# A change to a kernel

A Trainium2 kernel in raw Bass. Each change is traced through the code before it is run; then its result is given, and at the end why.

## The inputs

From the reference program:

~~~python
kernel_name = 'mk_rec_standalone_d1_rec_r8_6c65bb'
~~~

The reference program's inputs, by name, type and shape:

~~~text
r_dense_x: float32 [512, 13]
r_cat_idx: int32 [512, 26]
L0_rec_emb_table: float32 [26, 12500, 128]
L0_rec_Wd1: float32 [13, 512]
L0_rec_bd1: float32 [512]
L0_rec_Wd2: float32 [512, 256]
L0_rec_bd2: float32 [256]
L0_rec_Wdf: float32 [256, 128]
L0_rec_bdf: float32 [128]
L0_rec_Wt1: float32 [479, 1024]
L0_rec_bt1: float32 [1024]
L0_rec_Wt2: float32 [1024, 1024]
L0_rec_bt2: float32 [1024]
L0_rec_Wt3: float32 [1024, 512]
L0_rec_bt3: float32 [512]
L0_rec_Wt4: float32 [512, 256]
L0_rec_bt4: float32 [256]
L0_rec_Wo: float32 [256, 1]
L0_rec_bo: float32 [1]
~~~

## The kernel

This version passes the check below. Lines that stand in the diff are not repeated here, as marked.

~~~python
import concourse.bass as bass
from concourse import mybir
from contextlib import ExitStack
F32 = mybir.dt.float32
F32R = mybir.dt.float32r
I32 = mybir.dt.int32
U32 = mybir.dt.uint32
ALU = mybir.AluOpType
ACT = mybir.ActivationFunctionType
P = 128
# ... lines 11 to 22 stand in the diff
ROUND = 8
ROUNDS = GROUPS // ROUND
# ... lines 25 to 36 stand in the diff
for _name, _n in (("bd1", 4), ("bd2", 2), ("bdf", 1), ("bt1", M1), ("bt2", M2), ("bt3", M3), ("bo", 1)):
    COLS[_name] = _at
    _at += _n
N_SMALL = _at
def at_least(engine, sem, n):
    if n > 0:
        engine.wait_ge(sem, n)
def build(nc, x_t, cat_idx, emb, small, rows4, wd1, wd2, wdf, wt1, wt2, wt3, wt4, out):
    ctx = ExitStack()
    with ctx:
        def sb(name, shape, dt=F32, where=ctx):
            return where.enter_context(nc.sbuf_tensor(name, shape, dt))
        def pb(name, shape, dt=F32):
# ... lines 50 to 56 stand in the diff
        w3l = sb("w3l", [P, M2, TOP[3]], F32R)
        w4 = sb("w4", [P, M3, TOP[4]])
        sm = sb("sm", [P, N_SMALL])
        b4_wo = sb("b4_wo", [P, 2, TOP[4]])
        rows = [sb(f"rows{h}", [P, N_CAT, E]) for h in range(2)]
        zt = sb("zt", [P, GROUPS, Q, 32])
        s_ij = sb("s_ij", [P, NZ, GROUPS])
        xb = sb("xb", [P, NZ + HALF, 32])
# ... lines 65 to 114 stand in the diff
        zt_act = sem("zt_act")
        zt_dve = sem("zt_dve")
        gram_ready = sem("gram_ready")
        ex_act = sem("ex_act")
        ex_dve = sem("ex_dve")
        xb_ready = sem("xb_ready")
        xp_ready = sem("xp_ready")
        pairs_ready = sem("pairs_ready")
# ... lines 123 to 129 stand in the diff
        raw_ready = sem("raw_ready")
        turned = sem("turned")
        relu_act = sem("relu_act")
        relu_dve = sem("relu_dve")
        a3_ready = sem("a3_ready")
        l4_ready = sem("l4_ready")
        z4_ready = sem("z4_ready")
# ... lines 137 to 153 stand in the diff
            dst = s_ij[32 * q:32 * q + NZ, :, ROUND * r:ROUND * (r + 1)].rearrange("p j (k g) -> p k g j", k=2)
            return copy(dst, src)
        def evacuate_features(copy, g):
            f0, nf = Z_GROUPS[g]
            return copy(zt[:, :, :, f0:f0 + nf].rearrange("p g q f -> p f q g"),
                        gp[:, g % 4, 0:nf * P].rearrange("p (f q g) -> p f q g", f=nf, q=Q))
        block = ctx.enter_context(nc.Block())
# ... lines 161 to 188 stand in the diff
            sp.wait_ge(out_done, 16 * TILES)
        @block.gpsimd
        def _(pool):
            pool.iota(base[:], pattern=[[0, TILES], [VOCAB, N_CAT]], base=0, channel_multiplier=0).then_inc(base_made, 1)
            pool.memset(ident[:], 0.0).then_inc(ident_made, 1)
            pool.wait_ge(ident_made, 1)
            pool.affine_select(out=ident[:], in_=ident[:], compare_op=ALU.not_equal, fill=1.0, base=0,
                               pattern=[[-1, P]], channel_multiplier=1).then_inc(ident_made, 1)
# ... lines 197 to 232 stand in the diff
                    pe.wait_ge(gathered[t % 2][g], 16 * Z_GROUPS[g][1] * (t // 2 + 1))
                    if g >= 4 and g % 2 == 0:
# ... lines 235 to 276 stand in the diff
                pe.matmul(o, ah[:, k, :], wl[:, k, cols], start=False, stop=False)
                between()
                last = pe.matmul(o, ah[:, k, :], wh[:, k, cols], start=False, stop=(k == n - 1))
                if k < n - 1:
                    between()
# ... lines 282 to 412 stand in the diff
            ve.tensor_scalar(idx_clip[:], idx[:], float(-VOCAB), float(VOCAB - 1), ALU.max, ALU.min).then_inc(idx_step, 1)
# ... lines 414 to 438 stand in the diff
                               dense_t[:, t * P:(t + 1) * P].rearrange("p (q g) -> p q g", q=Q)).then_inc(zt_dve, 1)
# ... lines 440 to 450 stand in the diff
                ve.transpose(xb[:, NZ:NZ + HALF, :].rearrange("p j i -> p (j i)"), s_ij[:, 0:HALF, :].rearrange("p j g -> p (j g)")).then_inc(xb_ready, 1)
                ve.wait_ge(xb_ready, 2 * (t + 1))
# ... lines 453 to 497 stand in the diff
        for d in range(1, HALF + 1):
            lo, hi = sorted((i, (i + d) % NZ))
            rows.append(lo * (2 * NZ - lo - 1) // 2 + hi - lo - 1)
    return rows
def kernel(**inputs):
    import numpy as np
    import concourse.bacc as bacc
    from concourse.bass_utils import run_bass_kernel_spmd as run
    a = {k.replace("L0_rec_", ""): np.asarray(v) for k, v in inputs.items()}
    small = np.concatenate([np.broadcast_to(a[n], (P, 1)) if n == "bo" else a[n].reshape(-1, P).T for n in COLS], axis=1)
    order = pair_rows() + list(range(PAIRS, PAIRS + E))
    laid_out = {
        "x_t": a["r_dense_x"].T, "cat_idx": a["r_cat_idx"], "emb": a["emb_table"], "small": small,
        "rows4": np.concatenate([a["bt4"].reshape(1, -1), a["Wo"].reshape(1, -1)], axis=1), "wd1": a["Wd1"], "wd2": a["Wd2"], "wdf": a["Wdf"],
        "wt1": a["Wt1"][order], "wt2": a["Wt2"], "wt3": a["Wt3"], "wt4": a["Wt4"],
    }
    nc = bacc.Bacc("TRN2", target_bir_lowering=False, num_devices=1)
    arrays, args = {}, []
    for name, x in laid_out.items():
        x = np.ascontiguousarray(x)
        arrays[f"in_{name}"] = x
        args.append(nc.dram_tensor(f"in_{name}", x.shape, mybir.dt.from_np(x.dtype), kind="ExternalInput").ap())
    args.append(nc.dram_tensor("out_0", (BATCH, 1), F32, kind="ExternalOutput").ap())
    build(nc, *args)
    r = run(nc, [arrays], core_ids=[0])
    return r.results[0]["out_0"]
~~~

## The check

Each version is built for the chip and then run in the instruction-level simulator with its race detector on. The run must end, and the outputs must be finite and agree with the reference within bounds. A version can fail by a data race, a semaphore race, a deadlock, NaN or inf, wrong values, a read of memory that it has not written, or a refusal by the build. The simulator fills memory that was never written with NaN and refuses most reads of bytes that still belong to an earlier tile.

## Change 1, to the kernel above

~~~diff
--- before.py
+++ after.py
@@ -11,12 +11,16 @@
 N_CAT, N_CONT, E, VOCAB = 26, 13, 128, 12500
 BATCH = 512
 TILES = BATCH // P
+BOT = [N_CONT, 512, 256, E]
 NZ = N_CAT + 1
 HALF = NZ // 2
 PAIRS = NZ * HALF
 PAIR_CHUNKS = 3
 IC = NZ // PAIR_CHUNKS
 PC = IC * HALF
+TOP = [PAIRS + E, 1024, 1024, 512, 256]
+M1, M2, M3 = (n // P for n in TOP[1:4])
+HALF2 = TOP[2] // 2
 Q = 4
 GROUPS = P // Q
 GRAM_M = 32 * (Q - 1) + NZ
@@ -25,12 +29,7 @@
 ZG = 4
 Z_GROUPS = [(f, min(ZG, N_CAT - f)) for f in range(0, N_CAT, ZG)]
 NG = len(Z_GROUPS)
-BOT = [N_CONT, 512, 256, E]
-TOP = [PAIRS + E, 1024, 1024, 512, 256]
-M1, M2, M3 = (n // P for n in TOP[1:4])
-HALF2 = TOP[2] // 2
-FEATURE_SLOTS = 42
-STAGES = 4
+FEATURE_SLOTS = 28
 SPLIT_LOADS = M1 + M2 // 2
 COLS = {}
 _at = 0
@@ -50,7 +49,7 @@
             return ctx.enter_context(nc.psum_tensor(name, shape, dt))
         def sem(name):
             return ctx.enter_context(nc.semaphore(name))
-        w1 = sb("w1", [P, 4, TOP[1]])
+        w1 = sb("w1", [P, PAIR_CHUNKS, TOP[1]])
         w2h = sb("w2h", [P, M1, TOP[2]], F32R)
         w2l = sb("w2l", [P, M1, TOP[2]], F32R)
         w3h = sb("w3h", [P, M2, TOP[3]], F32R)
@@ -65,50 +64,61 @@
         xp = sb("xp", [P, NZ, HALF])
         xt = sb("xt", [P, PAIR_CHUNKS, P])
         dense_t = sb("dense_t", [P, BATCH])
+        pre = sb("pre", [P, M1, BATCH])
         ident = sb("ident", [P, P])
-        idx = sb("idx", [P, TILES, N_CAT], I32)
-        idx_neg = sb("idx_neg", [P, TILES, N_CAT], I32)
-        idx_clip = sb("idx_clip", [P, TILES, N_CAT], I32)
-        idx_wrap = sb("idx_wrap", [P, TILES, N_CAT], I32)
         row_of = sb("row_of", [P, TILES, N_CAT], I32)
-        base = sb("base", [P, TILES, N_CAT], I32)
         act = sb("act", [P, 4, P])
         a3 = sb("a3", [P, M3, P])
-        z4 = sb("z4", [P, 2, TOP[4]])
         logits = sb("logits", [P, TILES])
         probs = sb("probs", [P, TILES])
-        with ExitStack() as early:
-            xc = sb("xc", [N_CONT, BATCH], where=early)
-            wd1_sb = sb("wd1_sb", [N_CONT, BOT[1]], where=early)
-            wd2_sb = sb("wd2_sb", [P, 4, BOT[2]], where=early)
-            wdf_sb = sb("wdf_sb", [P, 2, BOT[3]], where=early)
-            h1 = sb("h1", [P, 4, BATCH], where=early)
-            h2 = sb("h2", [P, 2, BATCH], where=early)
-            stage01 = sb("stage01", [P, 1, 1024], where=early)
+        table_warm = sb("table_warm", [P, 1])
+        with ExitStack() as start:
+            w1d = sb("w1d", [P, TOP[1]], where=start)
+            wd2_sb = sb("wd2_sb", [P, 4, BOT[2]], where=start)
+            with ExitStack() as first:
+                wdf_sb = sb("wdf_sb", [P, 2, BOT[3]], where=first)
+                idx = sb("idx", [P, TILES, N_CAT], I32, where=first)
+                idx_clip = sb("idx_clip", [P, TILES, N_CAT], I32, where=first)
+                idx_neg = sb("idx_neg", [P, TILES, N_CAT], I32, where=first)
+                base = sb("base", [P, TILES, N_CAT], I32, where=first)
+            stage_a = sb("stage_a", [P, 1024], where=start)
+            stage_b = sb("stage_b", [P, 1024], where=start)
         a1h = sb("a1h", [P, M1, P], F32R)
         a1l = sb("a1l", [P, M1, P], F32R)
         a2h = sb("a2h", [P, M2, P], F32R)
         a2l = sb("a2l", [P, M2, P], F32R)
-        raw = sb("raw", [P, 2, HALF2])
-        stage = [rows[1][:, 8 * i:8 * i + 8, :].rearrange("p f e -> p (f e)") for i in range(3)]
-        stage += [stage01[:, i, :] for i in range(1)]
+        xc = act[:].rearrange("p a b -> p (a b)")[0:N_CONT, :]
+        wd1_sb = a3[:].rearrange("p a b -> p (a b)")[0:N_CONT, :]
+        h1 = pre[:, 0:4, :]
+        h2 = pre[:, 4:6, :]
+        raw = xb[:].rearrange("p j i -> p (j i)")[:, 0:2 * HALF2].rearrange("p (h n) -> p h n", h=2)
+        z4 = s_ij[:].rearrange("p j g -> p (j g)")[:, 0:2 * TOP[4]].rearrange("p (h n) -> p h n", h=2)
+        slots = [rows[1][:, 8 * i:8 * i + 8, :].rearrange("p f e -> p (f e)") for i in range(3)]
+        slots += [pre[:, 6:8, :].rearrange("p m n -> p (m n)"), stage_a[:], stage_b[:]]
+        SLOT = [0, 1, 2, 3, 0, 1, 2, 3, 5, 4, 5, 4]
+        IN_ROWS = 7
+        before = [max([j for j in range(n) if SLOT[j] == SLOT[n]], default=-1) for n in range(SPLIT_LOADS)]
         tp = pb("tp", [P, 2, 512])
         gp = pb("gp", [P, 4, 512])
         mp = pb("mp", [P, 2, 512])
         idx_in = sem("idx_in")
+        bottom_in = sem("bottom_in")
         small_in = sem("small_in")
-        bottom_in = sem("bottom_in")
         wd2_in = sem("wd2_in")
+        w1d_in = sem("w1d_in")
         w1_in = sem("w1_in")
         w4_in = sem("w4_in")
-        stage_in = [sem(f"stage_in{i}") for i in range(STAGES)]
+        rows4_in = sem("rows4_in")
+        slot_in = [sem(f"slot_in{i}") for i in range(len(slots))]
         base_made = sem("base_made")
         ident_made = sem("ident_made")
-        zt_zeroed = sem("zt_zeroed")
+        zeroed = sem("zeroed")
         idx_step = sem("idx_step")
         gathered = [[sem(f"gathered{h}_{g}") for g in range(NG)] for h in range(2)]
         bot_ready = sem("bot_ready")
         bot_out = sem("bot_out")
+        pre_ready = sem("pre_ready")
+        pre_out = sem("pre_out")
         w_hi = sem("w_hi")
         w_lo = sem("w_lo")
         ft_ready = sem("ft_ready")
@@ -123,7 +133,8 @@
         xt_ready = sem("xt_ready")
         l1_ready = sem("l1_ready")
         l1_out = sem("l1_out")
-        a_hi = sem("a_hi")
+        a1_hi = sem("a1_hi")
+        a2_hi = sem("a2_hi")
         a_lo = sem("a_lo")
         l2_ready = sem("l2_ready")
         l3_ready = sem("l3_ready")
@@ -137,17 +148,12 @@
         logits_ready = sem("logits_ready")
         probs_ready = sem("probs_ready")
         out_done = sem("out_done")
-        table = emb.rearrange("c v e -> (c v) e")
-        def stage_view(n):
-            return stage[n % STAGES]
-        def w_hi_of(n):
-            return w2h[:, n, :] if n < M1 else w3h[:, 2 * (n - M1):2 * (n - M1) + 2, :].rearrange("p k n -> p (k n)")
-        def w_lo_of(n):
-            return w2l[:, n, :] if n < M1 else w3l[:, 2 * (n - M1):2 * (n - M1) + 2, :].rearrange("p k n -> p (k n)")
+        def w_part(w2, w3, n):
+            return w2[:, n, :] if n < M1 else w3[:, 2 * (n - M1):2 * (n - M1) + 2, :].rearrange("p k n -> p (k n)")
         def bias(name, m):
             return sm[:, COLS[name] + m:COLS[name] + m + 1]
         def l1_bank(m):
-            return mp[:, m % 6, 0:P] if m % 6 < 2 else gp[:, m % 6 - 2, 0:P]
+            return gp[:, m % 5, 0:P] if m % 5 < 4 else mp[:, 0, 0:P]
         def extract(copy, r, q):
             b = 2 * (r % 2)
             src = gp[32 * q:32 * q + NZ, b:b + 2, 0:4 * Q * NZ].rearrange("p k (g c) -> p k g c", g=4)[:, :, :, NZ * q:NZ * (q + 1)]
@@ -161,28 +167,36 @@
         @block.sync
         def _(sp):
             sp.dma_start(idx[:], cat_idx.rearrange("(t p) c -> p t c", p=P)).then_inc(idx_in, 16)
+            sp.dma_start(wd1_sb[:], wd1).then_inc(bottom_in, 16)
             sp.dma_start(xc[:], x_t).then_inc(bottom_in, 16)
-            sp.dma_start(wd1_sb[:], wd1).then_inc(bottom_in, 16)
             sp.dma_start(sm[:], small).then_inc(small_in, 16)
             sp.dma_start(wd2_sb[:], wd2.rearrange("(k p) n -> p k n", p=P)).then_inc(wd2_in, 16)
             sp.dma_start(wdf_sb[:], wdf.rearrange("(k p) n -> p k n", p=P)).then_inc(wd2_in, 16)
-            sp.dma_start(b4_wo[:].rearrange("p a n -> p (a n)"),
-                         bass.AP(tensor=rows4.tensor, offset=rows4.offset, ap=[[0, P], [1, 2 * TOP[4]]])).then_inc(small_in, 16)
-            def load_stage(n):
-                at_least(sp, w_lo, n - STAGES + 1)
+            def load_to_split(n):
+                at_least(sp, w_lo, before[n] + 1)
+                if n == SLOT.index(4):
+                    sp.wait_ge(bot_out, 7)
+                    sp.wait_ge(idx_step, 4)
+                dst = slots[SLOT[n]]
                 if n < M1:
-                    src, dst = wt2[n * P:(n + 1) * P, :], stage_view(n)
+                    src = wt2[n * P:(n + 1) * P, :]
                 else:
                     k = 2 * (n - M1)
                     src = wt3[k * P:(k + 2) * P, :].rearrange("(k p) n -> p k n", p=P)
-                    dst = stage_view(n).rearrange("p (k n) -> p k n", k=2)
-                sp.dma_start(dst, src).then_inc(stage_in[n % STAGES], 16)
-            for n in range(SPLIT_LOADS):
-                load_stage(n)
+                    dst = dst.rearrange("p (k n) -> p k n", k=2)
+                sp.dma_start(dst, src).then_inc(slot_in[SLOT[n]], 16)
+            for n in range(4):
+                load_to_split(n)
+            sp.dma_start(w1d[:], wt1[PAIRS:PAIRS + E, :]).then_inc(w1d_in, 16)
+            for n in range(4, M1):
+                load_to_split(n)
             for c in range(PAIR_CHUNKS):
                 sp.dma_start(w1[0:PC, c, :], wt1[c * PC:(c + 1) * PC, :]).then_inc(w1_in, 16)
-            sp.dma_start(w1[:, 3, :], wt1[PAIRS:PAIRS + E, :]).then_inc(w1_in, 16)
             sp.dma_start(w4[:], wt4.rearrange("(k p) n -> p k n", p=P)).then_inc(w4_in, 16)
+            sp.dma_start(b4_wo[:].rearrange("p a n -> p (a n)"),
+                         bass.AP(tensor=rows4.tensor, offset=rows4.offset, ap=[[0, P], [1, 2 * TOP[4]]])).then_inc(rows4_in, 16)
+            for n in range(M1, SPLIT_LOADS):
+                load_to_split(n)
             for t in range(TILES):
                 sp.wait_ge(probs_ready, t + 1)
                 sp.dma_start(out[t * P:(t + 1) * P, :], probs[:, t:t + 1]).then_inc(out_done, 16)
@@ -197,36 +211,42 @@
             pool.wait_ge(idx_step, 4)
             for t in range(TILES):
                 if t == 1:
-                    pool.wait_ge(w_lo, SPLIT_LOADS)
+                    pool.wait_ge(w_lo, IN_ROWS)
                 at_least(pool, ft_ready, NG * (t - 1))
                 for g, (f0, nf) in enumerate(Z_GROUPS):
                     for f in range(f0, f0 + nf):
                         pool.indirect_dma_start(
-                            out=rows[t % 2][:, f, :], out_offset=None, in_=table,
+                            out=rows[t % 2][:, f, :], out_offset=None, in_=emb.rearrange("c v e -> (c v) e"),
                             in_offset=bass.IndirectOffsetOnAxis(ap=row_of[:, t, f:f + 1].bitcast(U32), axis=0),
                         ).then_inc(gathered[t % 2][g], 16)
         @block.tensor
         def _(pe):
-            pe.wait_ge(bottom_in, 32)
-            n = 0
-            for m in range(4):
-                at_least(pe, bot_out, n - 1)
-                pe.matmul(mp[:, n % 2, :], wd1_sb[:, m * P:(m + 1) * P], xc[:], start=True, stop=True).then_inc(bot_ready, 1)
-                n += 1
-            pe.wait_ge(wd2_in, 32)
-            for m in range(2):
-                at_least(pe, bot_out, n - 1)
-                for k in range(4):
-                    if m == 0:
-                        pe.wait_ge(bot_out, k + 1)
-                    last = pe.matmul(mp[:, n % 2, :], wd2_sb[:, k, m * P:(m + 1) * P], h1[:, k, :], start=(k == 0), stop=(k == 3))
+            def bottom():
+                pe.wait_ge(bottom_in, 32)
+                n = 0
+                for m in range(4):
+                    at_least(pe, bot_out, n - 1)
+                    pe.matmul(mp[:, n % 2, :], wd1_sb[:, m * P:(m + 1) * P], xc[:], start=True, stop=True).then_inc(bot_ready, 1)
+                    n += 1
+                pe.wait_ge(wd2_in, 32)
+                for m in range(2):
+                    at_least(pe, bot_out, n - 1)
+                    for k in range(4):
+                        if m == 0:
+                            pe.wait_ge(bot_out, k + 1)
+                        last = pe.matmul(mp[:, n % 2, :], wd2_sb[:, k, m * P:(m + 1) * P], h1[:, k, :], start=(k == 0), stop=(k == 3))
+                    last.then_inc(bot_ready, 1)
+                    n += 1
+                for k in range(2):
+                    pe.wait_ge(bot_out, 4 + k + 1)
+                    last = pe.matmul(mp[:, n % 2, :], wdf_sb[:, k, :], h2[:, k, :], start=(k == 0), stop=(k == 1))
                 last.then_inc(bot_ready, 1)
-                n += 1
-            for k in range(2):
-                pe.wait_ge(bot_out, 4 + k + 1)
-                last = pe.matmul(mp[:, n % 2, :], wdf_sb[:, k, :], h2[:, k, :], start=(k == 0), stop=(k == 1))
-            last.then_inc(bot_ready, 1)
-            pe.wait_ge(ident_made, 2)
+            def dense_products(m):
+                if m == 0:
+                    pe.wait_ge(bot_out, 7)
+                elif m >= 2:
+                    pe.wait_ge(pre_out, m - 1)
+                pe.matmul(mp[:, (m + 1) % 2, :], w1d[:, m * P:(m + 1) * P], dense_t[:], start=True, stop=True).then_inc(pre_ready, 1)
             def transpose_feature(t, f):
                 g, n = f // ZG, f % ZG
                 if n == 0:
@@ -235,42 +255,39 @@
                         pe.wait_ge(zt_act, 4 * t + g // 2 - 1)
                     elif g >= 4:
                         pe.wait_ge(zt_dve, 4 * t + g // 2)
-                turned_feature = pe.transpose(gp[:, g % 4, n * P:(n + 1) * P], rows[t % 2][:, f, :], ident[:])
+                    elif g == 0 and t >= 1:
+                        pe.wait_ge(l1_out, M1 * t)
+                feature = pe.transpose(gp[:, g % 4, n * P:(n + 1) * P], rows[t % 2][:, f, :], ident[:])
                 if n == Z_GROUPS[g][1] - 1:
-                    turned_feature.then_inc(ft_ready, 1)
-            def gram(t):
-                pe.wait_ge(zt_act, 4 * t + 4)
-                pe.wait_ge(zt_dve, 4 * t + 4)
-                for r in range(ROUNDS):
-                    if r >= 2:
-                        pe.wait_ge(ex_act, ROUNDS * t + r - 1)
-                        pe.wait_ge(ex_dve, ROUNDS * t + r - 1)
-                    for k in range(ROUND):
-                        g = ROUND * r + k
-                        bank = 2 * (r % 2) + k // 4
-                        last = pe.matmul(gp[0:GRAM_M, bank, Q * NZ * (k % 4):Q * NZ * (k % 4 + 1)],
-                                         zt[:, g, :, :].rearrange("p q f -> p (q f)")[:, 0:GRAM_M], zt[:, g, :, 0:NZ], start=True, stop=True)
-                    last.then_inc(gram_ready, 1)
+                    feature.then_inc(ft_ready, 1)
+            def gram(t, r):
+                if r == 0:
+                    pe.wait_ge(zt_act, 4 * t + 4)
+                    pe.wait_ge(zt_dve, 4 * t + 4)
+                if r >= 2:
+                    pe.wait_ge(ex_act, ROUNDS * t + r - 1)
+                    pe.wait_ge(ex_dve, ROUNDS * t + r - 1)
+                for k in range(ROUND):
+                    g = ROUND * r + k
+                    last = pe.matmul(gp[0:GRAM_M, 2 * (r % 2) + k // 4, Q * NZ * (k % 4):Q * NZ * (k % 4 + 1)],
+                                     zt[:, g, :, :].rearrange("p q f -> p (q f)")[:, 0:GRAM_M], zt[:, g, :, 0:NZ], start=True, stop=True)
+                last.then_inc(gram_ready, 1)
             def transpose_pairs(t):
                 pe.wait_ge(xp_ready, t + 1)
                 for c in range(PAIR_CHUNKS):
                     src = xp[:, IC * c:IC * (c + 1), :].rearrange("p i d -> p (i d)")
                     last = pe.transpose(tp[0:PC, 0, c * P:(c + 1) * P], src, ident[:])
                 last.then_inc(pairs_ready, 1)
-            def layer_1_dense(t, m):
-                if m in (2, 4):
-                    pe.wait_ge(ex_act, ROUNDS * t + 2 + m // 2)
-                    pe.wait_ge(ex_dve, ROUNDS * t + 2 + m // 2)
-                if m >= 6:
-                    pe.wait_ge(l1_out, M1 * t + m - 5)
-                pe.matmul(l1_bank(m), w1[:, 3, m * P:(m + 1) * P], dense_t[:, t * P:(t + 1) * P], start=True, stop=False)
-            def layer_1(t):
-                for m in range(M1):
-                    if m >= 6:
-                        layer_1_dense(t, m)
-                    for k in range(PAIR_CHUNKS):
-                        last = pe.matmul(l1_bank(m), w1[0:PC, k, m * P:(m + 1) * P], xt[0:PC, k, :], start=False, stop=(k == PAIR_CHUNKS - 1))
-                    last.then_inc(l1_ready, 1)
+            def layer_1(t, m):
+                if m == 0:
+                    pe.wait_ge(xt_ready, t + 1)
+                if m == 4 and t == 0:
+                    pe.wait_ge(pre_out, M1)
+                if m >= 5:
+                    pe.wait_ge(l1_out, M1 * t + m - 4)
+                for k in range(PAIR_CHUNKS):
+                    last = pe.matmul(l1_bank(m), w1[0:PC, k, m * P:(m + 1) * P], xt[0:PC, k, :], start=(k == 0), stop=(k == PAIR_CHUNKS - 1))
+                last.then_inc(l1_ready, 1)
             def product(o, ah, al, wh, wl, k, n, cols, between):
                 pe.matmul(o, al[:, k, :], wh[:, k, cols], start=(k == 0), stop=False)
                 between()
@@ -282,131 +299,178 @@
                 return last
             def turn(t, h):
                 pe.wait_ge(raw_ready, 3 * t + h + 1)
-                if h == 0:
-                    at_least(pe, z4_ready, t)
                 if h == 1:
                     pe.wait_ge(relu_act, 4 * t + 2)
                     pe.wait_ge(relu_dve, 4 * t + 2)
-                if h == 2:
-                    pe.wait_ge(relu_act, 4 * t + 4)
                 for c in range(4):
-                    o = tp[:, c // 2, (c % 2) * P:(c % 2 + 1) * P] if h < 2 else tp[:, 0, c * P:(c + 1) * P]
+                    o = tp[:, c // 2, (c % 2) * P:(c % 2 + 1) * P] if h < 2 else tp[:, 1, c * P:(c + 1) * P]
                     last = pe.transpose(o, raw[:, h % 2, c * P:(c + 1) * P], ident[:])
                 last.then_inc(turned, 1)
-            def layers_2_3(t):
-                slots = [0]
-                def nothing():
-                    pass
+            def layer_2(t):
+                done = [0]
                 def next_feature():
-                    slots[0] += 1
-                    f = slots[0] * N_CAT // FEATURE_SLOTS
-                    if t + 1 < TILES and f <= N_CAT and f > (slots[0] - 1) * N_CAT // FEATURE_SLOTS:
+                    done[0] += 1
+                    f = done[0] * N_CAT // FEATURE_SLOTS
+                    if t + 1 < TILES and f <= N_CAT and f > (done[0] - 1) * N_CAT // FEATURE_SLOTS:
                         transpose_feature(t + 1, f - 1)
                 if t == 0:
                     pe.wait_ge(w_lo, M1)
                 for h in range(2):
-                    pe.wait_ge(l1_out, M1 * t + 7 + h)
+                    if h == 0:
+                        pe.wait_ge(l1_out, M1 * t + 5)
+                    else:
+                        at_least(pe, z4_ready, t)
                     for k in range(M1):
                         if h == 0 and k % 2 == 0:
                             pe.wait_ge(a_lo, 8 * t + k // 2 + 1)
                         if h == 1 and k == 4:
                             turn(t, 0)
                         last = product(mp[:, h, :], a1h, a1l, w2h, w2l, k, M1, slice(h * HALF2, (h + 1) * HALF2),
-                                       next_feature if h else nothing)
+                                       next_feature if h == 1 or k >= 6 else lambda: None)
                     last.then_inc(l2_ready, 1)
+            def layer_3(t):
                 if t == 0:
                     pe.wait_ge(w_lo, SPLIT_LOADS)
                 for k in range(M2):
-                    if k == 2:
+                    if k == 1 and t + 1 == TILES:
                         turn(t, 1)
+                    if k == 6 and t + 1 < TILES:
+                        transpose_pairs(t + 1)
                     if k % 2 == 0:
                         pe.wait_ge(a_lo, 8 * t + 4 + k // 2 + 1)
-                    last = product(mp[:, 0, :], a2h, a2l, w3h, w3l, k, M2, slice(0, TOP[3]), next_feature)
+                    last = product(mp[:, 0, :], a2h, a2l, w3h, w3l, k, M2, slice(0, TOP[3]), lambda: None)
                 last.then_inc(l3_ready, 1)
             def layer_4(t):
                 if t == 0:
                     pe.wait_ge(w4_in, 16)
                 for k in range(M3):
                     pe.wait_ge(a3_ready, M3 * t + k + 1)
-                    last = pe.matmul(tp[:, 1, 0:TOP[4]], a3[:, k, :], w4[:, k, :], start=(k == 0), stop=(k == M3 - 1))
+                    last = pe.matmul(mp[:, 1, 0:TOP[4]], a3[:, k, :], w4[:, k, :], start=(k == 0), stop=(k == M3 - 1))
                 last.then_inc(l4_ready, 1)
-            for f in range(N_CAT):
+            bottom()
+            pe.wait_ge(ident_made, 2)
+            for f in range(4 * ZG):
                 transpose_feature(0, f)
-            gram(0)
+            pe.wait_ge(w1d_in, 16)
+            for m in range(4):
+                dense_products(m)
+            for f in range(4 * ZG, N_CAT):
+                transpose_feature(0, f)
+            for r in range(ROUNDS):
+                gram(0, r)
+            for m in range(4, M1):
+                dense_products(m)
+            transpose_pairs(0)
+            pe.wait_ge(w1_in, 48)
             for t in range(TILES):
-                if t == 0:
-                    pe.wait_ge(w1_in, 64)
-                for m in range(4):
-                    layer_1_dense(t, m)
-                transpose_pairs(t)
-                for m in range(4, 6):
-                    layer_1_dense(t, m)
-                pe.wait_ge(xt_ready, t + 1)
-                layer_1(t)
-                layers_2_3(t)
-                turn(t, 2)
+                for m in range(M1):
+                    if t >= 1 and m == 2:
+                        turn(t - 1, 2)
+                    if t >= 1 and m == 5:
+                        layer_4(t - 1)
+                    layer_1(t, m)
+                layer_2(t)
                 if t + 1 < TILES:
-                    gram(t + 1)
-                layer_4(t)
+                    for r in range(ROUNDS):
+                        if r == 1:
+                            turn(t, 1)
+                        gram(t + 1, r)
+                layer_3(t)
+            turn(TILES - 1, 2)
+            layer_4(TILES - 1)
         @block.scalar
         def _(sc):
             def split_hi(n):
-                sc.wait_ge(stage_in[n % STAGES], 16 * (n // STAGES + 1))
-                sc.copy(w_hi_of(n), stage_view(n)).then_inc(w_hi, 1)
-            sc.wait_ge(small_in, 32)
-            n_split = 0
-            for n in range(7):
-                name, dst = (("bd1", h1[:, n, :]) if n < 4 else ("bd2", h2[:, n - 4, :]) if n < 6 else ("bdf", dense_t[:]))
+                sc.wait_ge(slot_in[SLOT[n]], 16 * (SLOT[:n + 1].count(SLOT[n])))
+                sc.copy(w_part(w2h, w3h, n), slots[SLOT[n]]).then_inc(w_hi, 1)
+            def bottom_out(n):
+                name, m, dst = (("bd1", n, h1[:, n, :]) if n < 4 else ("bd2", n - 4, h2[:, n - 4, :]) if n < 6 else ("bdf", 0, dense_t[:]))
                 sc.wait_ge(bot_ready, n + 1)
-                sc.activation(dst, mp[:, n % 2, :], ACT.Relu, bias=bias(name, n if n < 4 else n - 4 if n < 6 else 0)).then_inc(bot_out, 1)
-                if n >= 2:
-                    split_hi(n_split)
-                    n_split += 1
+                sc.activation(dst, mp[:, n % 2, :], ACT.Relu, bias=bias(name, m)).then_inc(bot_out, 1)
+            def dense_products_out(m):
+                sc.wait_ge(pre_ready, m + 1)
+                sc.activation(pre[:, m, :], mp[:, (m + 1) % 2, :], ACT.Identity, bias=bias("bt1", m)).then_inc(pre_out, 1)
             def features(t, g):
                 sc.wait_ge(ft_ready, NG * t + g + 1)
                 evacuate_features(sc.copy, g).then_inc(zt_act, 1)
-            def gram(t):
-                at_least(sc, xb_ready, 2 * t)
-                for r in range(ROUNDS):
-                    sc.wait_ge(gram_ready, ROUNDS * t + r + 1)
-                    extract(sc.copy, r, 0)
-                    extract(sc.copy, r, 1).then_inc(ex_act, 1)
-            sc.wait_ge(zt_zeroed, 2)
-            for g in range(0, NG, 2):
-                features(0, g)
-                if g == 0:
-                    for n in range(n_split, SPLIT_LOADS):
-                        split_hi(n)
-            gram(0)
+            def gram(t, r):
+                if r == 0:
+                    at_least(sc, xb_ready, 2 * t)
+                sc.wait_ge(gram_ready, ROUNDS * t + r + 1)
+                extract(sc.copy, r, 0)
+                extract(sc.copy, r, 1).then_inc(ex_act, 1)
+            def relu_half(t, h):
+                sc.wait_ge(turned, 3 * t + h + 1)
+                sc.wait_ge(a_lo, 8 * t + 4 + 2 * h)
+                for c in range(2):
+                    sc.activation(act[:, c, :], tp[:, 0, c * P:(c + 1) * P], ACT.Relu, bias=bias("bt2", 4 * h + c)).then_inc(relu_act, 1)
+            def copy_sums(t, h, bank, ready, n):
+                sc.wait_ge(ready, n)
+                sc.copy(raw[:, h % 2, :], mp[:, bank, :]).then_inc(raw_ready, 1)
+            def relu_3(t):
+                sc.wait_ge(turned, 3 * t + 3)
+                for c in range(M3):
+                    sc.activation(a3[:, c, :], tp[:, 1, c * P:(c + 1) * P], ACT.Relu, bias=bias("bt3", c)).then_inc(a3_ready, 1)
+            def sigmoid(t):
+                sc.wait_ge(logits_ready, t + 1)
+                sc.activation(probs[:, t:t + 1], logits[:, t:t + 1], ACT.Sigmoid, bias=bias("bo", 0)).then_inc(probs_ready, 1)
+            sc.wait_ge(ident_made, 2)
+            sc.activation(table_warm[:], ident[:, 0:1], ACT.Relu)
+            sc.wait_ge(small_in, 16)
+            for n in range(4):
+                bottom_out(n)
+            split_hi(0)
+            split_hi(1)
+            bottom_out(4)
+            split_hi(2)
+            split_hi(3)
+            bottom_out(5)
+            split_hi(4)
+            bottom_out(6)
+            split_hi(5)
+            sc.wait_ge(zeroed, 2)
+            features(0, 0)
+            features(0, 2)
+            for m in range(4):
+                dense_products_out(m)
+                if m % 2:
+                    split_hi(6 + m // 2)
+            features(0, 4)
+            features(0, 6)
+            for r in range(ROUNDS):
+                gram(0, r)
+            for m in range(4, M1):
+                dense_products_out(m)
             for t in range(TILES):
                 more = t + 1 < TILES
-                for m in range(M1):
-                    sc.wait_ge(l1_ready, M1 * t + m + 1)
-                    at_least(sc, a_lo, 8 * t + m // 2 - 1)
-                    sc.activation(act[:, m % 4, :], l1_bank(m), ACT.Relu, bias=bias("bt1", m)).then_inc(l1_out, 1)
-                for h in range(2):
-                    sc.wait_ge(l2_ready, 2 * t + h + 1)
-                    sc.copy(raw[:, h, :], mp[:, h, :]).then_inc(raw_ready, 1)
-                    if more and h == 0:
-                        features(t + 1, 0)
-                    sc.wait_ge(turned, 3 * t + h + 1)
-                    sc.wait_ge(a_lo, 8 * t + 4 + 2 * h)
-                    for c in range(2):
-                        sc.activation(act[:, c, :], tp[:, 0, c * P:(c + 1) * P], ACT.Relu, bias=bias("bt2", 4 * h + c)).then_inc(relu_act, 1)
-                    if more and h == 0:
-                        features(t + 1, 2)
+                for n in range(M1 // 2):
+                    sc.wait_ge(l1_out, M1 * t + 2 * n + 2)
+                    sc.activation(a1h[:, 2 * n:2 * n + 2, :], act[:, 2 * (n % 2):2 * (n % 2) + 2, :], ACT.Relu).then_inc(a1_hi, 1)
+                    if t >= 1 and n == 0:
+                        relu_3(t - 1)
+                    if t == 0:
+                        split_hi(M1 + n)
+                if t >= 1:
+                    sigmoid(t - 1)
+                if more:
+                    features(t + 1, 0)
+                copy_sums(t, 0, 0, l2_ready, 2 * t + 1)
+                if more:
+                    features(t + 1, 2)
+                relu_half(t, 0)
                 if more:
                     features(t + 1, 4)
                     features(t + 1, 6)
-                sc.wait_ge(l3_ready, t + 1)
-                sc.copy(raw[:, 0, :], mp[:, 0, :]).then_inc(raw_ready, 1)
-                sc.wait_ge(turned, 3 * t + 3)
-                for c in range(M3):
-                    sc.activation(a3[:, c, :], tp[:, 0, c * P:(c + 1) * P], ACT.Relu, bias=bias("bt3", c)).then_inc(a3_ready, 1)
-                if more:
-                    gram(t + 1)
-                sc.wait_ge(logits_ready, t + 1)
-                sc.activation(probs[:, t:t + 1], logits[:, t:t + 1], ACT.Sigmoid, bias=bias("bo", 0)).then_inc(probs_ready, 1)
+                copy_sums(t, 1, 1, l2_ready, 2 * t + 2)
+                if more:
+                    gram(t + 1, 0)
+                relu_half(t, 1)
+                if more:
+                    for r in range(1, ROUNDS):
+                        gram(t + 1, r)
+                copy_sums(t, 2, 0, l3_ready, t + 1)
+            relu_3(TILES - 1)
+            sigmoid(TILES - 1)
         @block.vector
         def _(ve):
             ve.wait_ge(idx_in, 16)
@@ -414,25 +478,15 @@
             ve.wait_ge(idx_step, 1)
             ve.tensor_scalar(idx_neg[:], idx_clip[:], 0.0, float(VOCAB), ALU.is_lt, ALU.mult).then_inc(idx_step, 1)
             ve.wait_ge(idx_step, 2)
-            ve.tensor_tensor(idx_wrap[:], idx_clip[:], idx_neg[:], ALU.add).then_inc(idx_step, 1)
+            ve.tensor_tensor(idx[:], idx_clip[:], idx_neg[:], ALU.add).then_inc(idx_step, 1)
             ve.wait_ge(idx_step, 3)
             ve.wait_ge(base_made, 1)
-            ve.tensor_tensor(row_of[:], idx_wrap[:], base[:], ALU.add).then_inc(idx_step, 1)
-            ve.memset(s_ij[:], 0.0).then_inc(zt_zeroed, 1)
-            ve.memset(zt[:, :, :, NZ:32], 0.0).then_inc(zt_zeroed, 1)
+            ve.tensor_tensor(row_of[:], idx[:], base[:], ALU.add).then_inc(idx_step, 1)
+            ve.memset(s_ij[:], 0.0).then_inc(zeroed, 1)
+            ve.memset(zt[:, :, :, NZ:32], 0.0).then_inc(zeroed, 1)
             def split_lo(n):
                 ve.wait_ge(w_hi, n + 1)
-                ve.tensor_tensor(w_lo_of(n), stage_view(n), w_hi_of(n).bitcast(F32), ALU.subtract).then_inc(w_lo, 1)
-            for n in range(4):
-                split_lo(n)
-            ve.wait_ge(small_in, 32)
-            ve.wait_ge(bot_out, 7)
-            def last_layer(t):
-                ve.wait_ge(l4_ready, t + 1)
-                ve.tensor_tensor(z4[:, 0, :], tp[:, 1, 0:TOP[4]], b4_wo[:, 0, :], ALU.add).then_inc(z4_ready, 1)
-                ve.wait_ge(z4_ready, t + 1)
-                ve.scalar_tensor_tensor(out=z4[:, 1, :], in0=z4[:, 0, :], scalar=0.0, in1=b4_wo[:, 1, :], op0=ALU.max,
-                                        op1=ALU.mult, accum_out=logits[:, t:t + 1]).then_inc(logits_ready, 1)
+                ve.tensor_tensor(w_part(w2l, w3l, n), slots[SLOT[n]], w_part(w2h, w3h, n).bitcast(F32), ALU.subtract).then_inc(w_lo, 1)
             def dense_feature(t):
                 at_least(ve, gram_ready, ROUNDS * t)
                 ve.tensor_copy(zt[:, :, :, N_CAT].rearrange("p g q -> p q g"),
@@ -440,11 +494,11 @@
             def features(t, g):
                 ve.wait_ge(ft_ready, NG * t + g + 1)
                 evacuate_features(ve.tensor_copy, g).then_inc(zt_dve, 1)
-            def gram(t):
-                for r in range(ROUNDS):
-                    ve.wait_ge(gram_ready, ROUNDS * t + r + 1)
-                    extract(ve.tensor_copy, r, 2)
-                    extract(ve.tensor_copy, r, 3).then_inc(ex_dve, 1)
+            def gram(t, r):
+                ve.wait_ge(gram_ready, ROUNDS * t + r + 1)
+                extract(ve.tensor_copy, r, 2)
+                extract(ve.tensor_copy, r, 3).then_inc(ex_dve, 1)
+            def gather_pairs(t):
                 ve.wait_ge(ex_act, ROUNDS * (t + 1))
                 ve.wait_ge(ex_dve, ROUNDS * (t + 1))
                 ve.transpose(xb[:, 0:NZ, :].rearrange("p j i -> p (j i)"), s_ij[:].rearrange("p j g -> p (j g)")).then_inc(xb_ready, 1)
@@ -453,45 +507,78 @@
                 flat = xb[:].rearrange("p j i -> p (j i)")
                 diagonals = bass.AP(tensor=flat.tensor, offset=flat.offset + 32, ap=[list(flat.ap[0]), [33, NZ], [32, HALF]])
                 ve.tensor_copy(xp[:], diagonals).then_inc(xp_ready, 1)
-            def split(t, n, ah, al, k, src):
-                ve.tensor_copy(ah[:, k:k + 2, :], src).then_inc(a_hi, 1)
-                ve.wait_ge(a_hi, 8 * t + n + 1)
-                ve.tensor_tensor(al[:, k:k + 2, :], src, ah[:, k:k + 2, :].bitcast(F32), ALU.subtract).then_inc(a_lo, 1)
+            def pairs_out(t):
+                ve.wait_ge(pairs_ready, t + 1)
+                ve.tensor_copy(xt[0:PC, :, :], tp[0:PC, 0, 0:PAIR_CHUNKS * P].rearrange("p (c b) -> p c b", c=PAIR_CHUNKS)).then_inc(xt_ready, 1)
+            def layer_1_out(t, m):
+                ve.wait_ge(l1_ready, M1 * t + m + 1)
+                at_least(ve, a_lo, 8 * t + m // 2 - 1)
+                ve.tensor_tensor(act[:, m % 4, :], l1_bank(m), pre[:, m, t * P:(t + 1) * P], ALU.add).then_inc(l1_out, 1)
+            def layer_1_lo(t, n):
+                ve.wait_ge(a1_hi, 4 * t + n + 1)
+                ve.scalar_tensor_tensor(out=a1l[:, 2 * n:2 * n + 2, :], in0=act[:, 2 * (n % 2):2 * (n % 2) + 2, :], scalar=0.0,
+                                        in1=a1h[:, 2 * n:2 * n + 2, :].bitcast(F32), op0=ALU.max, op1=ALU.subtract).then_inc(a_lo, 1)
+            def half_2(t, h):
+                ve.wait_ge(turned, 3 * t + h + 1)
+                ve.wait_ge(a_lo, 8 * t + 4 + 2 * h)
+                for c in range(2):
+                    ve.tensor_scalar(act[:, 2 + c, :], tp[:, 1, c * P:(c + 1) * P], bias("bt2", 4 * h + 2 + c), 0.0,
+                                     ALU.add, ALU.max).then_inc(relu_dve, 1)
+                for n, relus in ((0, relu_act), (1, relu_dve)):
+                    k = 4 * h + 2 * n
+                    ve.wait_ge(relus, 4 * t + 2 * h + 2)
+                    ve.tensor_copy(a2h[:, k:k + 2, :], act[:, 2 * n:2 * n + 2, :]).then_inc(a2_hi, 1)
+                    ve.wait_ge(a2_hi, 4 * t + 2 * h + n + 1)
+                    ve.tensor_tensor(a2l[:, k:k + 2, :], act[:, 2 * n:2 * n + 2, :], a2h[:, k:k + 2, :].bitcast(F32), ALU.subtract).then_inc(a_lo, 1)
+            def last_layers(t):
+                ve.wait_ge(l4_ready, t + 1)
+                ve.tensor_tensor(z4[:, 0, :], mp[:, 1, 0:TOP[4]], b4_wo[:, 0, :], ALU.add).then_inc(z4_ready, 1)
+                ve.wait_ge(z4_ready, t + 1)
+                ve.scalar_tensor_tensor(out=z4[:, 1, :], in0=z4[:, 0, :], scalar=0.0, in1=b4_wo[:, 1, :], op0=ALU.max,
+                                        op1=ALU.mult, accum_out=logits[:, t:t + 1]).then_inc(logits_ready, 1)
+            for n in range(6):
+                split_lo(n)
+            ve.wait_ge(bot_out, 7)
             dense_feature(0)
             features(0, 1)
-            for n in range(4, SPLIT_LOADS):
-                split_lo(n)
             features(0, 3)
+            split_lo(6)
+            split_lo(7)
             features(0, 5)
-            gram(0)
+            for r in range(ROUNDS):
+                gram(0, r)
+            gather_pairs(0)
+            ve.wait_ge(rows4_in, 16)
             for t in range(TILES):
                 more = t + 1 < TILES
-                ve.wait_ge(pairs_ready, t + 1)
-                ve.tensor_copy(xt[0:PC, :, :], tp[0:PC, 0, 0:PAIR_CHUNKS * P].rearrange("p (c b) -> p c b", c=PAIR_CHUNKS)).then_inc(xt_ready, 1)
-                if t >= 1:
-                    last_layer(t - 1)
+                pairs_out(t)
                 if more:
                     dense_feature(t + 1)
+                layer_1_out(t, 0)
+                layer_1_out(t, 1)
                 for n in range(M1 // 2):
-                    ve.wait_ge(l1_out, M1 * t + 2 * n + 2)
-                    split(t, n, a1h, a1l, 2 * n, act[:, 2 * (n % 2):2 * (n % 2) + 2, :])
-                for h in range(2):
-                    ve.wait_ge(turned, 3 * t + h + 1)
-                    ve.wait_ge(a_lo, 8 * t + 4 + 2 * h)
-                    for c in range(2):
-                        ve.tensor_scalar(act[:, 2 + c, :], tp[:, 1, c * P:(c + 1) * P], bias("bt2", 4 * h + 2 + c), 0.0,
-                                         ALU.add, ALU.max).then_inc(relu_dve, 1)
-                    ve.wait_ge(relu_act, 4 * t + 2 * h + 2)
-                    split(t, 4 + 2 * h, a2h, a2l, 4 * h, act[:, 0:2, :])
-                    ve.wait_ge(relu_dve, 4 * t + 2 * h + 2)
-                    split(t, 5 + 2 * h, a2h, a2l, 4 * h + 2, act[:, 2:4, :])
-                    if more and h == 0:
-                        features(t + 1, 1)
-                if more:
+                    if n < M1 // 2 - 1:
+                        layer_1_out(t, 2 * n + 2)
+                        layer_1_out(t, 2 * n + 3)
+                    layer_1_lo(t, n)
+                    if t >= 1 and n == 1:
+                        last_layers(t - 1)
+                if t == 0:
+                    for n in range(M1, SPLIT_LOADS):
+                        split_lo(n)
+                if more:
+                    features(t + 1, 1)
                     features(t + 1, 3)
+                half_2(t, 0)
+                if more:
                     features(t + 1, 5)
-                    gram(t + 1)
-            last_layer(TILES - 1)
+                    gram(t + 1, 0)
+                half_2(t, 1)
+                if more:
+                    for r in range(1, ROUNDS):
+                        gram(t + 1, r)
+                    gather_pairs(t + 1)
+            last_layers(TILES - 1)
 def pair_rows():
     rows = []
     for i in range(NZ):
~~~

### Trace

1. The hunks, in the diff's order.
- Constants: BOT/TOP/M1..M3 move up, FEATURE_SLOTS goes 42 to 28, STAGES goes.
- SBUF: w1 shrinks to 3 chunks. `pre`, `table_warm`, `w1d`, `stage_a` and `stage_b` are new. Nested stacks `start` and `first` appear. xc and wd1_sb, h1 and h2, raw, and z4 become views of act, a3, pre, xb and s_ij. Six slots use SLOT and `before`.
- Semaphores: slot_in, pre_ready, pre_out, w1d_in, rows4_in, a1_hi and a2_hi are added.
- l1_bank becomes modulo 5. SP load order changes. The Pool wait becomes IN_ROWS=7.
- PE: dense product is hoisted (`dense_products`), layer 1 loses its dense part, layer_4(t-1) and turn(t-1,2) move into tile t, and layer_4 moves to mp bank 1.
- ACT and DVE are reordered. a1h is made on ACT, layer 1 sums on DVE, and splits 8..11 move into tile 0.

2. Space, bytes per partition. w1 12288, w2h and w2l 65536, w3h and w3l 32768, w4 4096, sm 112, b4_wo 2048, rows 26624, zt 16384, s_ij 3456, xb 5120, xp 1404, xt 1536, dense_t 2048, pre 16384, ident 512, row_of 416, act and a3 4096, and the small ones 36. That is 194864. `start` holds w1d, wd2_sb, stage_a and stage_b, 16384, and a1h..a2l reuse the same 16384. The total is 211248. The Trainium skill's SBUF page gives about 208 KiB usable, 212992. It fits, and the old version summed to about 212300.

3. Does stage_a overwrite `first`? wdf_sb and the four index buffers take 1024+1664=2688 bytes, all under stage_a. The first load to slot 4 is n=9, guarded by `sp.wait_ge(bot_out, 7)` and `sp.wait_ge(idx_step, 4)`. These cover the last wdf_sb matmul and the last reads of idx and base. stage_b lies beyond them.

4. a1h over w1d: ACT writes a1h after dense_products_out(7), which waited pre_ready 8, so w1d has been read. a1l over wd2_sb: DVE passed `ve.wait_ge(bot_out, 7)`. a2h and a2l over the stages: DVE writes them after its own split_lo(11), which waited w_hi 12. No clash.

5. pre against h1, h2 and slot 3. h1 and h2 are dead at bot_ready 7. pre[6:8] is slot 3, last read by split_lo(7). dense_products(6) follows gram(0), which waits zt_dve 4, and that increment comes from features(0,5), behind split_lo(7) on the VectorE FIFO. Ordered.

6. raw over xb. copy_sums(t,2) waits l3_ready t+1, and PE reaches that after transpose_pairs(t+1) waited xp_ready t+2, so the diagonal read is over. gather_pairs(t+1) follows half_2(t,1), which waited turned 3t+2, so raw halves 0 and 1 have been read. Both hold.

7. z4 over s_ij. ACT's next extracts follow sigmoid(t-1), which waits logits_ready t. z4 dirties partitions 27..31 of each block, which become xb columns 27..31. The diagonals read columns 0..26 only (offset 32, step 33, 27 entries). The stale values never matter.

8. PSUM. Layer 1 m=0..3 use gp 0..3 after xt_ready, which follows ex_act and ex_dve 4(t+1). m=5 waits l1_out 8t+1. m=4 uses mp 0: for t=0 after pre_out 8, later after turn(t-1,2) waited raw_ready 3t. layer_2 h=0 waits l1_out 8t+5, and h=1 waits z4_ready t. Feature calls number 5+23=28, so all 26 features are issued.

9. Early slots. SLOT=[0,1,2,3,0,1,2,3,5,4,5,4]. Loads 4..7 wait w_lo 1..4. DVE runs split_lo(0..5) at once, while ACT runs split_hi(0..5) between and after bottom outputs. ACT splits 6 and 7 follow dense outputs 1 and 3, which need the bottom outputs, features 0..15 and w1d. Pool's wait for 7 covers slots 0..2 in rows[1]. No cycle so far.

10. Late slots. `before[8]` = -1, so load 8 is free. `before[9]` = -1, so load 9 needs only the bottom waits. `before[10]` = 8, since SLOT[8]=SLOT[10]=5, so `at_least(sp, w_lo, before[n] + 1)` waits w_lo ≥ 9. `before[11]` = 9, so w_lo ≥ 10. Who makes w_lo 9, and when? Only split_lo increments it, and the ninth is split_lo(8).

11. DVE in tile 0 runs `for n in range(M1 // 2)` with `layer_1_lo(t, n)` to n=3, and only afterwards `for n in range(M1, SPLIT_LOADS): split_lo(n)`. layer_1_lo(0,3) executes `ve.wait_ge(a1_hi, 4 * t + n + 1)`, that is a1_hi ≥ 4.

12. ACT in tile 0:
- n=0 gives a1_hi 1, then split_hi(8).
- n=1 gives a1_hi 2, then split_hi(9).
- n=2 gives a1_hi 3, then split_hi(10).
- n=3 would give a1_hi 4.

split_hi(10) waits slot_in[5] ≥ 16*SLOT[:11].count(5) = 32. Load 8 gave 16, and the other 16 comes from load 10.

13. Can the circle be escaped? ACT at split_hi(10) waits for load 10. SP at load 10 waits for w_lo 9. DVE reaches split_lo(8) only after a1_hi 4. a1_hi 4 is issued by ACT after split_hi(10). Each engine runs its own stream in order, and no other printed line increments a1_hi, w_lo or slot_in[5]. DVE does get as far as layer_1_lo(0,3): it needs l1_out 8 and a_lo values up to 2 for m=7 (8t+3-1), both available, and then it stops. PE stops in layer_2(0), waiting a_lo 4. Nothing frees them on any schedule.

14. Could a race be met sooner? The accesses before this point, in steps 3 to 5 and 9, are ordered by printed waits. ident is read by ACT after ident_made 2. idx is rewritten after idx_step 2, past its only earlier read. Operand types are ordinary fp32 or int32, and no GpSimd instruction touches PSUM.

15. Weighing: the cycle among ACT, SP and DVE in tile 0 is certain and independent of timing, and nothing found earlier breaks. The forecast is that the kernel will stop with engines waiting on each other for ever.

Verdict before the run: it deadlocks (chance of passing: 3 in 100).

### Result

The version deadlocked.

~~~text
DeadlockException: Deadlock detected!
simulate(): machine quiescent with 22 timeline(s) still parked — deadlock:
  core 0 I-1404: parked on SemWait { wait: SyncWait { sync_type: semaphore, id: 113, ant_name: Some("slot_in5"), wait_mode: sem_ge_imm, wait_value: Some(32), wait_reg: None }, receive_overhead_ns: 8 }
  core 0 I-1667: parked on SemWait { wait: SyncWait { sync_type: semaphore, id: 150, ant_name: Some("a1_hi"), wait_mode: sem_ge_imm, wait_value: Some(4), wait_reg: None }, receive_overhead_ns: 7 }
[cut]
~~~

## Trying a fix

Steps 10 to 13 found it. The printed ScalarE wait for `slot_in5` at 32 is split_hi(10); the VectorE wait for `a1_hi` at 4 is layer_1_lo(0,3). The repair must issue split_lo(8) and split_lo(9) inside VectorE's tile-0 loop, mirroring ScalarE.

~~~diff
--- before.py
+++ after.py
@@ -564,7 +564,6 @@
                     if t >= 1 and n == 1:
                         last_layers(t - 1)
-                if t == 0:
-                    for n in range(M1, SPLIT_LOADS):
-                        split_lo(n)
+                    if t == 0:
+                        split_lo(M1 + n)
                 if more:
                     features(t + 1, 1)
~~~

split_lo(8) now needs only a1_hi 1 and w_hi 9, so w_lo 9 releases load 10; split_lo(9) likewise releases load 11. ScalarE can then reach a1_hi 4. The order and count of w_lo stay 8 to 11, and a2h and a2l are still written after split_lo(11). No space changes. The remaining risk is a race or wrong value in the reordered later tiles that the deadlock hid; the printed waits there appear complete. Chance of passing: 84 in 100.

The patched version failed with a data race.

~~~text
RaceCondition: Single-core race (core 0)
WRITE(a2h) without proper synchronization with prior op READ(stage_a) which is DVE instruction #47, but this WRITE is only synchronized with DVE instructions through #46.
Prior Instruction I-1675 : DVE TensorTensor wait:S[w_hi]>=12 out=[dt.float32r@w3l_set+3072:[[4096, 128], [1, 1024]]] in=[dt.float32@stage_a_set:[[1024, 128], [1, 1024]], dt.float32@w3h_set+3072:[[4096, 128], [1, 1024]]] op=AluOpType.subtract  update:S[w_lo]++1
Current Instruction I-1685 : DVE TensorCopy wait:S[relu_act]>=2 out=[dt.float32r@a2h_set:[[1024, 128], [1, 256]]] in=[dt.float32@act_set:[[512, 128], [1, 256]]]  update:S[a2_hi]++1
~~~

### A second try, on top of the first

The first fault is gone: split_lo(11), the read of `stage_a` by VectorE instruction #47, now runs. A fault behind it shows. `a2h` reuses the bytes of `stage_a`, and the first `ve.tensor_copy(a2h...)` in half_2(0,0) is synchronized only through #46. Step 4 relied on VectorE program order, but the read and the later write need a completion wait even on one engine. The change placed split_lo(8) to split_lo(11) in tile 0 with no wait on `w_lo` before half_2. The same does not hold for `a2l` over `stage_b`, last read by split_lo(10), which stands ahead of #46. The repair must make VectorE wait for `w_lo` at SPLIT_LOADS, 12, once after the tile-0 loop and before either write; one wait there covers both buffers.

~~~diff
--- before.py
+++ after.py
@@ -566,4 +566,6 @@
                     if t == 0:
                         split_lo(M1 + n)
+                if t == 0:
+                    ve.wait_ge(w_lo, SPLIT_LOADS)
                 if more:
                     features(t + 1, 1)
~~~

w_lo reaches exactly 12 from increments that VectorE has already issued, eight before tile 0 and four in its loop, so the wait cannot block for ever. It orders all reads of stage_a and stage_b before a2h and a2l. Later reuse of s_ij by z4, xb by raw, and act is covered by xb_ready, xp_ready, logits_ready and a_lo. A later race or wrong value that this stop hid is still possible. Chance of passing: 83 in 100.

The patched version passed the check.

The patched version passes: the ring is cured, and so is the reported race, by one wait. It was not run on a chip, and no run tested the wait for `a2l` alone. Nor is it shown that a chip would meet the race of `a2h`: the read and the write stand in VectorE's in-order queue with four VectorE instructions between them, two feature copies and two `tensor_scalar`. The added wait meets the rule of the check and may change nothing on a chip. Given up is the free order of `layer_1_lo(0, 3)`, now behind `split_lo(10)`. Corrections: "must issue split_lo(8) and split_lo(9)": only 8 had to come before `layer_1_lo(0, 3)`. "needs only a1_hi 1 and w_hi 9": the VectorE stream also needs `l1_ready` 4 first.

## Why change 1 failed

Two rules decide the case. The first is in the code and the first message: each engine runs its block in program order, and no other printed line raises the semaphores of the ring. The earlier kernel finished all splits on ACT and DVE before its tile loop, so no refill of a slot could wait on a tile. The Trainium skill's page "Debugging Trainium Hangs" names unsatisfiable semaphore waits as a cause, so a chip would hang too (not run).

The second is the check's own, from the second message: a write over bytes that an earlier compute instruction read needs a wait or an explicit drain that covers that read, even when both are on one engine. Before the change `stage01` began 21504 bytes into `early`, while `a2h` and `a2l` ended at 16384. The staged bytes therefore never became theirs.

The trace in hindsight. The forecast was right, and by the real cause: steps 10 to 13 decided it. The recounts hold: 211248 bytes, 28 feature calls, `before[10]` = 8, `w_lo` stopping at 8. Three steps hold a false point. Step 13 says that VectorE "needs l1_out 8" to get as far as `layer_1_lo(0, 3)`; VectorE raises that semaphore itself, and what it waits for is `l1_ready` 8. The ring does not rest on this. Step 14 says "Operand types are ordinary fp32 or int32"; `w2h`, `w3h`, `a1h` and the like are F32R, and the gather offsets are bitcast to U32. Step 4 ends "No clash" from program order for `a2h` and `a2l`; once the ring was gone, the run reported a race of `a2h` with `stage_a`. The runs settle that the build accepts these operands and the space. The patched version settles, for the simulator only, the other overlays of steps 3 to 7.

To carry over. When staging slots are reused and the split work moves into a loop where two engines already wait on each other, write out each engine's order and check that the increment freeing a slot does not depend, directly or through another engine, on anything that comes after the wait for the refill. Then, to pass this check, see that each later write over a slot's bytes has a wait or an explicit drain that covers the slot's last read, also on the same engine.
